# A change to a kernel

A Trainium2 kernel in raw Bass. Each change is traced through the code before it is run; then its result is given, and at the end why.

## The inputs

From the reference program:

~~~python
kernel_name = 'mk_dlrm_tower_d1_rec_r8_53da0d'
~~~

The reference program's inputs, by name, type and shape:

~~~text
dense_ctx: float32 [512, 16]
ids: int32 [512, 32]
tbl_0: float32 [1250, 32]
tbl_1: float32 [1250, 32]
tbl_2: float32 [125000, 32]
tbl_3: float32 [1250, 32]
tbl_4: float32 [12500, 32]
tbl_5: float32 [1250, 32]
tbl_6: float32 [1000, 32]
tbl_7: float32 [12500, 32]
tbl_8: float32 [12500, 32]
tbl_9: float32 [1250, 32]
tbl_10: float32 [1000, 32]
tbl_11: float32 [125000, 32]
tbl_12: float32 [12500, 32]
tbl_13: float32 [1250, 32]
tbl_14: float32 [1250, 32]
tbl_15: float32 [125000, 32]
tbl_16: float32 [125000, 32]
tbl_17: float32 [1000, 32]
tbl_18: float32 [1250, 32]
tbl_19: float32 [1250, 32]
tbl_20: float32 [1000, 32]
tbl_21: float32 [1000, 32]
tbl_22: float32 [1000, 32]
tbl_23: float32 [1000, 32]
tbl_24: float32 [12500, 32]
tbl_25: float32 [1000, 32]
tbl_26: float32 [1250, 32]
tbl_27: float32 [1000, 32]
tbl_28: float32 [1250, 32]
tbl_29: float32 [1250, 32]
tbl_30: float32 [1250, 32]
tbl_31: float32 [1000, 32]
W_top1: float32 [272, 512]
b_top1: float32 [512]
W_top2: float32 [512, 256]
b_top2: float32 [256]
W_top3: float32 [256, 1]
L0_rec_W0: float32 [1024, 128]
L0_rec_W1: float32 [4096, 128]
~~~

## The kernel

This version passes the check below.

~~~python
import concourse.bass as bass
from concourse import mybir
from contextlib import ExitStack
P = 128
F = 32
D = 32
C = 128
HALF = F // 2
QTR = F // 4
ROT = QTR // 2
EXT = QTR + ROT
QPAIRS = QTR * ROT
OWN = 2 * QPAIRS
PAIRS = OWN + QTR * QTR
Q = P // D
BB = P // Q
UB = 8
UNITS = BB // UB
GB = 4
QUARTER_OF_BLOCK = [0, 2, 1, 3]
BANK = 512
EMB_RING = 2
def build(nc, ids, tables, W0, W1, W_top1, b_top1, W_top2, b_top2, W_top3, dense, identity, out, scratch, scratch_q):
    fp32, i32 = mybir.dt.float32, mybir.dt.int32
    ALU, ACT = mybir.AluOpType, mybir.ActivationFunctionType
    B = ids.shape[0]
    TILES = B // P
    NX = dense.shape[1]
    H1, H2 = W_top1.shape[1], W_top2.shape[1]
    M1, M2 = H1 // P, H2 // P
    ctx = ExitStack()
    with ctx:
        def sb(name, shape, dt=fp32):
            return ctx.enter_context(nc.sbuf_tensor(name, shape, dt))
        def sem(name):
            return ctx.enter_context(nc.semaphore(name))
        def view(handle, offset, dims, part=None):
            whole = handle[tuple(slice(None) for _ in handle.shape)] if part is None else \
                handle[(slice(*part),) + tuple(slice(None) for _ in handle.shape[1:])]
            return bass.AP(whole.tensor, whole.offset + offset, [list(whole.ap[0])] + dims)
        idx = sb("idx", [P, TILES, F], i32)
        emb = sb("emb", [P, EMB_RING, F * D])
        ET = sb("ET", [P, 4, EXT, BB])
        z = sb("z", [P, 2, UB, 2 * PAIRS])
        z2 = sb("z2", [P, 2, UB, 2 * F])
        E = sb("E", [P, 2, UB, Q * F])
        T = sb("T", [P, 4 * HALF * P])
        TX, TOWN, TSG = 0, 2 * HALF * P, 3 * HALF * P
        VX = sb("VX", [P, 2, HALF, C])
        VO = sb("VO", [P, HALF, C])
        VS = sb("VS", [P, QTR, C])
        W0g = sb("W0g", [P, QTR, C])
        w1 = sb("w1", [P, F, C])
        w0T = sb("w0T", [P, F * F])
        w0x = sb("w0x", [P, 2, HALF, HALF])
        w0xq = sb("w0xq", [P, 2, 2, QTR, QTR])
        w0sym = sb("w0sym", [P, 4, QTR, EXT])
        w0pair = sb("w0pair", [P, 2, PAIRS])
        corrX = sb("corrX", [P, 2, 2, HALF, C])
        corrO = sb("corrO", [P, 2, HALF, C])
        corrS = sb("corrS", [P, QTR, C])
        ident = sb("ident", [P, P])
        dense_in = sb("dense_in", [P, TILES, NX])
        denseT = sb("denseT", [NX, B])
        wt3 = sb("wt3", [P, M2])
        bt1 = sb("bt1", [P, M1])
        bt2 = sb("bt2", [P, M2])
        x = sb("x", [P, 2, P])
        xd = sb("xd", [NX, P])
        yrow = sb("yrow", [1, B])
        w0 = view(corrX, 0, [[C, F * F // P], [1, C]])
        mlp_room = [0, 2 * M1, 3 * M1, 3 * M1 + M1 * M2, 4 * M1 + M1 * M2, 4 * M1 + M1 * M2 + M2]
        wt1, wt1d, wt2, h1, h2 = (w1[:, lo:hi, :] for lo, hi in zip(mlp_room, mlp_room[1:]))
        wt1 = wt1.rearrange("p (k m) c -> p k (m c)", k=2)
        wt1d = wt1d[0:NX, :, :].rearrange("p m c -> p (m c)")
        wt2 = wt2.rearrange("p (k m) c -> p k (m c)", k=M1)
        cross = T
        cross_q = view(corrX, 2 * HALF * C, [[1, 2 * QTR * C]])
        def bank(name):
            return ctx.enter_context(nc.psum_tensor(name, [P, BANK], fp32))
        pair_ps = [[bank(f"pair{s}_{c}") for c in range(2)] for s in range(2)]
        sg_ps = [bank(f"sg_{c}") for c in range(2)]
        acc_ps = bank("acc")
        hid_ps = bank("hid")
        setup_ps = [pair_ps[0][0], pair_ps[0][1], pair_ps[1][0], pair_ps[1][1], sg_ps[0], sg_ps[1]]
        last_h1_ps = [pair_ps[0][0], pair_ps[0][1], pair_ps[1][0], pair_ps[1][1]]
        last_h2_ps = sg_ps
        assert (M1, M2) == (len(last_h1_ps), len(last_h2_ps))
        def x_copy(s, c, col):
            return (view(T, TX + s * HALF * P + col, [[1, GB * Q], [P, HALF]], (0, PAIRS)),
                    view(pair_ps[s][c], (1 - s) * HALF, [[F, GB * Q], [1, HALF]], (0, PAIRS)))
        def own_copy(s, c, col):
            return (view(T, TOWN + col, [[1, GB * Q], [P, HALF]], (s * OWN, (s + 1) * OWN)),
                    view(pair_ps[s][c], s * HALF, [[F, GB * Q], [1, HALF]], (0, OWN)))
        def sg_copy(g, part, c, col):
            return (view(T, TSG + g * QTR * P + col, [[1, GB * Q], [P, QTR]], (64 * part, 64 * part + 64)),
                    view(sg_ps[c], part * QTR, [[HALF, GB * Q], [1, QTR]], (64 * g, 64 * g + 64)))
        ids_loaded = sem("ids_loaded")
        w0_loaded = sem("w0_loaded")
        ident_loaded = sem("ident_loaded")
        w1_loaded = [sem(f"w1_loaded{n}") for n in range(F * C // BANK)]
        dense_loaded = sem("dense_loaded")
        w0g_loaded = sem("w0g_loaded")
        mlp_loaded = sem("mlp_loaded")
        gathered = [[sem(f"gathered{i}_{g}") for g in range(4)] for i in range(EMB_RING)]
        setup_mm = sem("setup_mm")
        setup_act = sem("setup_act")
        setup_dve = sem("setup_dve")
        w0x_ready = sem("w0x_ready")
        w0sym_ready = sem("w0sym_ready")
        w0pair_ready = sem("w0pair_ready")
        corr_zero = sem("corr_zero")
        w0pair_zero = sem("w0pair_zero")
        E_zero = sem("E_zero")
        quarters_stored = [sem(f"quarters_stored{s}") for s in range(2)]
        half_stored = [sem(f"half_stored{s}") for s in range(2)]
        corrX_loaded = [sem(f"corrX_loaded{s}") for s in range(2)]
        corrO_loaded = sem("corrO_loaded")
        v_x = sem("v_x")
        vx1_first = sem("vx1_first")
        v_own = sem("v_own")
        v_squares = sem("v_squares")
        et_ready = sem("et_ready")
        z_ready = [sem(f"z_ready{s}") for s in range(2)]
        e_ready = sem("e_ready")
        t_formed = sem("t_formed")
        t_act = sem("t_act")
        t_dve = sem("t_dve")
        acc_ready = sem("acc_ready")
        x_ready = sem("x_ready")
        h1_mm = sem("h1_mm")
        h1_ready = sem("h1_ready")
        h2_mm = sem("h2_mm")
        h2_ready = sem("h2_ready")
        last_h1_mm = sem("last_h1_mm")
        last_h1_act = sem("last_h1_act")
        last_h1_dve = sem("last_h1_dve")
        last_h2_mm = sem("last_h2_mm")
        last_h2_act = sem("last_h2_act")
        last_h2_dve = sem("last_h2_dve")
        y_mm = sem("y_mm")
        y_ready = sem("y_ready")
        y_stored = sem("y_stored")
        WPB = BANK // C
        N_W0T = F * F // BANK
        N_CROSS = N_W0T
        QUARTER_BANKS = QTR // WPB
        CROSS_BANKS = QUARTER_BANKS + 2 * HALF // WPB
        N_X = N_CROSS + 2 * CROSS_BANKS
        N_OWN = N_X + 2 * HALF // WPB
        N_SQ = N_OWN + HALF // WPB
        N_DENSE = N_SQ + QTR // WPB
        N_SETUP = N_DENSE + 1
        def act_banks(n):
            return n if n > 1 else n + 1
        def cross_bank(s, r, w):
            return N_CROSS + s * CROSS_BANKS + r * (HALF // WPB) + w
        def quarter_bank(s, w):
            return cross_bank(s, 2, w)
        MLP_LOADS = 6
        STORES_QUARTER, STORES_HALF = 3, 8
        LOADS_QUARTER, LOADS_HALF = 3, 8
        block = ctx.enter_context(nc.Block())
        @block.sync
        def _(sp):
            sp.dma_start(idx[:, :, :], ids.rearrange("(t p) f -> p t f", p=P)).then_inc(ids_loaded, 16)
            sp.dma_start(w0[:, :, :], W0.rearrange("(t p) c -> p t c", p=P)).then_inc(w0_loaded, 16)
            sp.dma_start(ident[:, :], identity).then_inc(ident_loaded, 16)
            for n in range(F // WPB):
                sp.dma_start(w1[:, n * WPB:(n + 1) * WPB, :],
                             W1.rearrange("(h m) j -> m h j", m=C)[:, n * WPB:(n + 1) * WPB, :]).then_inc(w1_loaded[n], 16)
            for t in range(TILES):
                sp.dma_start(dense_in[:, t, :],
                             dense[t * P:(t + 1) * P, :].rearrange("(q b) n -> b q n", q=Q)).then_inc(dense_loaded, 16)
            for j, quarter in enumerate(QUARTER_OF_BLOCK):
                sp.dma_start(W0g[32 * j:32 * j + F, :, :],
                             W0.rearrange("(f h) c -> f h c", h=F)[:, quarter * QTR:(quarter + 1) * QTR, :])\
                  .then_inc(w0g_loaded, 16)
            def store(dst, src, stored):
                sp.dma_start(dst.rearrange("w o t j -> (o t) w j"), src).then_inc(stored, 16)
            def store_quarters(s):
                sp.wait_ge(setup_act, act_banks(quarter_bank(s, QUARTER_BANKS - 1)))
                for u in range(2):
                    cells, done = scratch_q[2 * s + u], quarters_stored[s]
                    src = cross_q[u * 64:(u + 1) * 64, s * QTR * C:(s + 1) * QTR * C].rearrange("p (w j) -> p w j", j=C)
                    store(cells[0:QTR, 0:QTR, :, :], src, done)
                    store(cells[QTR:EXT, 0:QTR, :, :], src[:, 0:ROT, :], done)
                    store(cells[0:QTR, QTR:EXT, :, :], src[0:ROT * QTR, :, :], done)
            def store_half(s, r):
                sp.wait_ge(setup_act, act_banks(cross_bank(s, r, HALF // WPB - 1)))
                cells, done = scratch[s], half_stored[s]
                src = cross[:, (s * 2 + r) * HALF * C:(s * 2 + r + 1) * HALF * C].rearrange("p (w j) -> p w j", j=C)
                o = r * EXT
                for u in range(2):
                    store(cells[u * EXT:u * EXT + QTR, o:o + QTR, :, :], src[:, u * QTR:(u + 1) * QTR, :], done)
                own = src[:, r * QTR:(r + 1) * QTR, :]
                store(cells[o + QTR:o + EXT, o:o + QTR, :, :], own[:, 0:ROT, :], done)
                store(cells[o:o + QTR, o + QTR:o + EXT, :, :], own[0:ROT * HALF, :, :], done)
            def load_rotations(dst, row, cells, off, so, sw, width, loaded):
                for which, step, rotations in ((0, so, ROT), (1, sw, ROT - 1)):
                    sp.dma_start(dst[row:row + rotations * QTR, which, :, :].rearrange("r t j -> r (t j)"),
                                 bass.AP(cells.tensor, off + step, [[step, rotations], [so + sw, QTR], [1, width]]))\
                      .then_inc(loaded, 16)
            def load_quarter(g):
                so, sw = QTR * C, EXT * QTR * C
                cells = scratch_q[g][:, :, :, :]
                other = (1 - g % 2) * QTR
                load_rotations(corrO[:, :, other:other + QTR, :], g * QPAIRS, cells, 0, so, sw, QTR * C, corrO_loaded)
                row = 32 * QUARTER_OF_BLOCK[g + 1 - 2 * (g % 2)] + g * QTR
                sp.dma_start(corrS[row:row + QTR, :, :].rearrange("r t j -> r (t j)"),
                             bass.AP(cells.tensor, 0, [[so + sw, QTR], [1, QTR * C]])).then_inc(corrO_loaded, 16)
            def load_half(s):
                so, sw = HALF * C, 2 * EXT * HALF * C
                cells = scratch[s][:, :, :, :]
                for u in range(2):
                    load_rotations(corrX[:, s, :, :, :], u * QPAIRS, cells, u * EXT * (so + sw), so, sw, HALF * C,
                                   corrX_loaded[s])
                for which, step_p, step_q in ((0, sw, so), (1, so, sw)):
                    sp.dma_start(corrX[OWN:PAIRS, s, which, :, :].rearrange("r t j -> r (t j)"),
                                 bass.AP(cells.tensor, EXT * step_q, [[step_p, QTR], [step_q, QTR], [1, HALF * C]]))\
                      .then_inc(corrX_loaded[s], 16)
                for v in range(2):
                    row = 32 * QUARTER_OF_BLOCK[2 * (1 - s) + v] + s * HALF
                    sp.dma_start(corrS[row:row + HALF, :, :].rearrange("r t j -> r (t j)"),
                                 bass.AP(cells.tensor, v * QTR * C, [[EXT * (so + sw), 2], [so + sw, QTR], [1, QTR * C]]))\
                      .then_inc(corrX_loaded[s], 16)
            store_half(0, 0)
            store_half(0, 1)
            store_quarters(0)
            store_half(1, 0)
            for g in range(4):
                sp.wait_ge(gathered[0][g], 16 * QTR)
            store_half(1, 1)
            sp.wait_ge(corr_zero, 3)
            sp.wait_ge(half_stored[0], 16 * STORES_HALF)
            load_half(0)
            store_quarters(1)
            sp.wait_ge(quarters_stored[0], 16 * 2 * STORES_QUARTER)
            load_quarter(0)
            load_quarter(1)
            sp.wait_ge(quarters_stored[1], 16 * 2 * STORES_QUARTER)
            load_quarter(2)
            load_quarter(3)
            sp.wait_ge(half_stored[1], 16 * STORES_HALF)
            load_half(1)
            sp.wait_ge(setup_mm, N_SETUP)
            sp.dma_start(wt1[:, :, :], W_top1[0:2 * C, :].rearrange("(k p) n -> p k n", p=P)).then_inc(mlp_loaded, 16)
            sp.dma_start(wt1d[:, :], W_top1[2 * C:2 * C + NX, :]).then_inc(mlp_loaded, 16)
            sp.dma_start(wt2[:, :, :], W_top2.rearrange("(k p) n -> p k n", p=P)).then_inc(mlp_loaded, 16)
            sp.dma_start(wt3[:, :], W_top3).then_inc(mlp_loaded, 16)
            sp.dma_start(bt1[:, :], b_top1).then_inc(mlp_loaded, 16)
            sp.dma_start(bt2[:, :], b_top2).then_inc(mlp_loaded, 16)
            sp.wait_ge(y_ready, TILES)
            sp.dma_start(out.rearrange("b o -> o b"), yrow[0:1, :]).then_inc(y_stored, 16)
            sp.wait_ge(y_stored, 16)
        @block.gpsimd
        def _(pool):
            pool.wait_ge(ids_loaded, 16)
            for t in range(TILES):
                if t >= EMB_RING:
                    pool.wait_ge(et_ready, 2 * (t - EMB_RING + 1))
                for f in range(F):
                    pool.indirect_dma_start(
                        out=emb[:, t % EMB_RING, f * D:(f + 1) * D], out_offset=None, in_=tables[f][:, :],
                        in_offset=bass.IndirectOffsetOnAxis(ap=idx[:, t, f:f + 1], axis=0),
                    ).then_inc(gathered[t % EMB_RING][f // QTR], 16)
                    if t == 1 and f == 3 * QTR - 1:
                        pool.wait_ge(setup_act, act_banks(N_SETUP - 1))
                        pool.wait_ge(corrX_loaded[1], 16 * LOADS_HALF)
                        nc.gpsimd.tensor_tensor(VX[:, 1, :, :], VX[:, 1, :, :], corrX[:, 1, 0, :, :], ALU.add)\
                          .then_inc(vx1_first, 1)
        @block.scalar
        def _(act):
            def setup_copy(n, dst, rows=P):
                act.wait_ge(setup_mm, n + 1)
                nc.scalar.copy(dst, setup_ps[n % 6][0:rows, :]).then_inc(setup_act, 1)
            def spread(u, ring):
                for q in range(Q):
                    lo, hi = q * D, (q + 1) * D
                    nc.scalar.copy(view(E, ring * UB * Q * F + q * F, [[Q * F, UB], [QTR, 4], [1, QTR]], (lo, hi)),
                                   view(ET, u * UB, [[1, UB], [EXT * BB, 4], [BB, QTR]], (lo, hi)))
                nc.scalar.copy(view(z2, ring * UB * 2 * F + F, [[2 * F, UB], [QTR, 4], [1, QTR]]),
                               view(ET, u * UB, [[1, UB], [EXT * BB, 4], [BB, QTR]])).then_inc(e_ready, 1)
            def empty(u, c, group):
                col = (u * UB + c * GB) * Q
                act.wait_ge(t_formed, group)
                for g in range(2):
                    for part in range(2):
                        nc.scalar.copy(*sg_copy(g, part, c, col))
                nc.scalar.copy(*own_copy(0, c, col))
                nc.scalar.copy(*x_copy(0, c, col)).then_inc(t_act, 1)
            def mlp_input(t, last=False):
                if not last:
                    nc.scalar.copy(xd[:, :], denseT[:, bass.ts(t, P)])
                act.wait_ge(acc_ready, t + 1)
                nc.scalar.copy(x[:, :, :], acc_ps[:, 0:2 * P].rearrange("p (k b) -> p k b", k=2)).then_inc(x_ready, 1)
            def mlp_hidden1(t):
                act.wait_ge(h1_mm, t + 1)
                for m in range(M1):
                    last = nc.scalar.activation(h1[:, m, :], hid_ps[:, m * P:(m + 1) * P], ACT.Relu, bias=bt1[:, m:m + 1])
                last.then_inc(h1_ready, 1)
            def mlp_hidden2(t):
                act.wait_ge(h2_mm, t + 1)
                for m in range(M2):
                    last = nc.scalar.activation(h2[:, m, :], hid_ps[:, m * P:(m + 1) * P], ACT.Relu, bias=bt2[:, m:m + 1])
                last.then_inc(h2_ready, 1)
            def mlp_output(t):
                act.wait_ge(y_mm, t + 1)
                nc.scalar.copy(yrow[0:1, bass.ts(t, P)].rearrange("o (q b) -> o b q", q=Q),
                               hid_ps[0:1, 0:P].rearrange("o (b q) -> o b q", q=Q)).then_inc(y_ready, 1)
            def tile(t, first):
                if not first:
                    act.wait_ge(et_ready, 2 * (t + 1))
                for u in range(UNITS):
                    if not (first and u < 2):
                        act.wait_ge(t_formed, 2 * (t * UNITS + u) - 2)
                    if not (first and u == 0):
                        spread(u, u % 2)
                    if first and u == 1:
                        for s in range(2):
                            act.wait_ge(half_stored[s], 16 * STORES_HALF)
                    if not first:
                        if u == 1:
                            mlp_input(t - 1)
                        if u == 3:
                            mlp_hidden1(t - 1)
                    if u >= 1:
                        for c in range(2):
                            empty(u - 1, c, 2 * (t * UNITS + u - 1) + c + 1)
                for c in range(2):
                    empty(UNITS - 1, c, 2 * (t * UNITS + UNITS - 1) + c + 1)
                if not first:
                    mlp_hidden2(t - 1)
                    mlp_output(t - 1)
            setup_copy(0, w0T[:, 0:BANK])
            for s in range(2):
                for r in range(2):
                    for w in range(HALF // WPB):
                        setup_copy(cross_bank(s, r, w), view(cross, (s * 2 + r) * HALF * C + w * BANK, [[1, BANK]]))
                for w in range(QUARTER_BANKS):
                    setup_copy(quarter_bank(s, w), cross_q[:, s * QTR * C + w * BANK:s * QTR * C + (w + 1) * BANK])
            for n in range(N_X, N_OWN):
                setup_copy(n, view(VX, (n - N_X) * BANK, [[1, BANK]]))
            for n in range(N_OWN, N_SQ):
                setup_copy(n, view(VO, (n - N_OWN) * BANK, [[1, BANK]]))
            act.wait_ge(E_zero, 1)
            act.wait_ge(et_ready, 2)
            spread(0, 0)
            for n in range(N_SQ, N_DENSE):
                setup_copy(n, view(VS, (n - N_SQ) * BANK, [[1, BANK]]))
            setup_copy(N_DENSE, denseT[:, :], NX)
            tile(0, True)
            act.wait_ge(mlp_loaded, 16 * MLP_LOADS)
            with act.Fori(1, TILES) as t:
                tile(t, False)
            mlp_input(TILES - 1, last=True)
            for m in range(0, M1, 2):
                act.wait_ge(last_h1_mm, m + 1)
                nc.scalar.activation(h1[:, m, :], last_h1_ps[m][:, 0:P], ACT.Relu, bias=bt1[:, m:m + 1])\
                  .then_inc(last_h1_act, 1)
            act.wait_ge(last_h2_mm, 1)
            nc.scalar.activation(h2[:, 0, :], last_h2_ps[0][:, 0:P], ACT.Relu, bias=bt2[:, 0:1]).then_inc(last_h2_act, 1)
            mlp_output(TILES - 1)
        @block.vector
        def _(dve):
            def correct_x(s, which):
                dve.wait_ge(corrX_loaded[s], 16 * LOADS_HALF)
                v = VX[:, s, :, :]
                nc.vector.tensor_tensor(v, v, corrX[:, s, which, :, :], ALU.add).then_inc(v_x, 1)
                dve.wait_ge(v_x, s + which + 1)
            def correct_own(which):
                dve.wait_ge(corrO_loaded, 16 * 4 * LOADS_QUARTER)
                nc.vector.tensor_tensor(VO[:, :, :], VO[:, :, :], corrO[:, which, :, :], ALU.add).then_inc(v_own, 1)
                dve.wait_ge(v_own, which + 1)
            def transpose_half(t, s, slot, gathers):
                for g in range(2 * s, 2 * s + 2):
                    dve.wait_ge(gathered[slot][g], gathers)
                    nc.vector.transpose(view(ET, g * EXT * BB, [[1, QTR * BB]]), emb[:, slot, g * QTR * D:(g + 1) * QTR * D])
                    last = nc.vector.transpose(view(ET, (g * EXT + QTR) * BB, [[1, ROT * BB]]),
                                               emb[:, slot, g * QTR * D:(g * QTR + ROT) * D])
                last.then_inc(et_ready, 1)
                dve.wait_ge(et_ready, 2 * t + s + 1)
            def products(u, ring, s):
                o, zo = u * UB, ring * UB * 2 * PAIRS + s * PAIRS
                for v in range(2):
                    eo = (2 * s + v) * EXT * BB + o
                    nc.vector.tensor_tensor(view(z, zo + v * QPAIRS, [[2 * PAIRS, UB], [QTR, ROT], [1, QTR]]),
                                            view(ET, eo, [[1, UB], [0, ROT], [BB, QTR]]),
                                            view(ET, eo + BB, [[1, UB], [BB, ROT], [BB, QTR]]), ALU.mult)
                eo = 2 * s * EXT * BB + o
                nc.vector.tensor_tensor(view(z, zo + OWN, [[2 * PAIRS, UB], [QTR, QTR], [1, QTR]]),
                                        view(ET, eo, [[1, UB], [BB, QTR], [0, QTR]]),
                                        view(ET, eo + EXT * BB, [[1, UB], [0, QTR], [BB, QTR]]), ALU.mult)
                e = view(ET, eo, [[1, UB], [EXT * BB, 2], [BB, QTR]])
                nc.vector.tensor_tensor(view(z2, ring * UB * 2 * F + s * HALF, [[2 * F, UB], [QTR, 2], [1, QTR]]),
                                        e, e, ALU.mult).then_inc(z_ready[s], 1)
            def empty(u, c, group):
                col = (u * UB + c * GB) * Q
                dve.wait_ge(t_formed, group)
                nc.vector.tensor_copy(*own_copy(1, c, col))
                nc.vector.tensor_copy(*x_copy(1, c, col)).then_inc(t_dve, 1)
            def tile(t, slot, gathers, first):
                if not first:
                    dve.wait_ge(e_ready, t * UNITS)
                for s in range(2):
                    transpose_half(t, s, slot, gathers)
                    for u in range(2):
                        if not first and s == 0:
                            dve.wait_ge(t_formed, 2 * (t * UNITS + u) - 2)
                        products(u, u, s)
                if first:
                    for s in range(2):
                        dve.wait_ge(half_stored[s], 16 * STORES_HALF)
                for u in range(UNITS):
                    if u >= 2:
                        dve.wait_ge(t_formed, 2 * (t * UNITS + u) - 2)
                        for s in range(2):
                            products(u, u % 2, s)
                    if u >= 1:
                        for c in range(2):
                            empty(u - 1, c, 2 * (t * UNITS + u - 1) + c + 1)
                            if first and u == UNITS - 1:
                                dve.wait_ge(setup_act, act_banks(N_SETUP - 1))
                                correct_x(0, c)
                for c in range(2):
                    empty(UNITS - 1, c, 2 * (t * UNITS + UNITS - 1) + c + 1)
                if first:
                    correct_own(0)
                    correct_own(1)
                    dve.wait_ge(vx1_first, 1)
                    correct_x(1, 1)
                    nc.vector.tensor_tensor(VS[:, :, :], VS[:, :, :], corrS[:, :, :], ALU.add).then_inc(v_squares, 1)
            nc.vector.memset(w0pair[:, :, :], 0.0).then_inc(w0pair_zero, 1)
            nc.vector.memset(E[:, :, :, :], 0.0).then_inc(E_zero, 1)
            dve.wait_ge(setup_mm, 2)
            nc.vector.tensor_copy(w0T[:, BANK:2 * BANK], setup_ps[1][:, :]).then_inc(setup_dve, 1)
            dve.wait_ge(setup_act, 1)
            dve.wait_ge(setup_dve, 1)
            for s in range(2):
                nc.vector.tensor_tensor(w0x[:, s, :, :],
                                        view(w0T, s * HALF * F + (1 - s) * HALF, [[F, HALF], [1, HALF]]),
                                        view(w0T, (1 - s) * HALF * F + s * HALF, [[1, HALF], [F, HALF]]), ALU.add)\
                  .then_inc(w0x_ready, 1)
            for u in range(2):
                last = nc.vector.tensor_tensor(
                    view(w0xq, u * QTR * QTR, [[2 * QTR * QTR, 2], [QTR, QTR], [1, QTR]]),
                    view(w0T, u * QTR * F + (1 - u) * QTR, [[HALF * (F + 1), 2], [F, QTR], [1, QTR]]),
                    view(w0T, (1 - u) * QTR * F + u * QTR, [[HALF * (F + 1), 2], [1, QTR], [F, QTR]]), ALU.add)
            last.then_inc(w0x_ready, 1)
            for q0, q1 in ((0, QTR), (QTR, EXT)):
                last = nc.vector.tensor_tensor(
                    view(w0sym, q0, [[QTR * EXT, 4], [EXT, QTR], [1, q1 - q0]]),
                    view(w0T, 0, [[QTR * (F + 1), 4], [F, QTR], [1, q1 - q0]]),
                    view(w0T, 0, [[QTR * (F + 1), 4], [1, QTR], [F, q1 - q0]]), ALU.add)
            last.then_inc(w0sym_ready, 1)
            dve.wait_ge(w0sym_ready, 1)
            dve.wait_ge(w0x_ready, 3)
            dve.wait_ge(w0pair_zero, 1)
            for s in range(2):
                nc.vector.tensor_copy(view(w0pair, s * PAIRS, [[QPAIRS, 2], [QTR, ROT - 1], [1, QTR]]),
                                      view(w0sym, 2 * s * QTR * EXT + 1, [[QTR * EXT, 2], [1, ROT - 1], [EXT + 1, QTR]]))
            nc.vector.tensor_copy(view(w0pair, QTR * (ROT - 1), [[PAIRS, 2], [QPAIRS, 2], [1, ROT]]),
                                  view(w0sym, ROT, [[2 * QTR * EXT, 2], [QTR * EXT, 2], [EXT + 1, ROT]]))
            nc.vector.tensor_copy(w0pair[:, :, OWN:PAIRS], view(w0xq, 0, [[2 * QTR * QTR, 2], [1, QTR * QTR]]))\
              .then_inc(w0pair_ready, 1)
            nc.vector.memset(corrX[0:OWN, :, 1, :, :], 0.0).then_inc(corr_zero, 1)
            nc.vector.memset(corrO[:, :, :, :], 0.0).then_inc(corr_zero, 1)
            nc.vector.memset(corrS[:, :, :], 0.0).then_inc(corr_zero, 1)
            tile(0, 0, 16 * QTR, True)
            tile(1, 1, 16 * QTR, False)
            with dve.Fori(1, TILES // EMB_RING) as i:
                for slot in range(EMB_RING):
                    tile(i * EMB_RING + slot, slot, (i + 1) * (16 * QTR), False)
            dve.wait_ge(mlp_loaded, 16 * MLP_LOADS)
            for m in range(1, M1, 2):
                dve.wait_ge(last_h1_mm, m + 1)
                nc.vector.tensor_scalar(h1[:, m, :], last_h1_ps[m][:, 0:P], bt1[:, m:m + 1], 0.0, ALU.add, ALU.max)\
                  .then_inc(last_h1_dve, 1)
            dve.wait_ge(last_h2_mm, 1)
            nc.vector.tensor_scalar(h2[:, 1, :], last_h2_ps[1][:, 0:P], bt2[:, 1:2], 0.0, ALU.add, ALU.max)\
              .then_inc(last_h2_dve, 1)
        @block.tensor
        def _(pe):
            def setup_bank(n):
                if n - 6 == 1:
                    pe.wait_ge(setup_dve, 1)
                elif n >= 6:
                    pe.wait_ge(setup_act, act_banks(n - 6))
                return setup_ps[n % 6]
            def w1_fields(h):
                return w1[:, h:h + WPB, :].rearrange("m w j -> m (w j)")
            def form(u, t, first):
                ring = u % 2
                for s in range(2):
                    pe.wait_ge(z_ready[s], t * UNITS + u + 1)
                pe.wait_ge(e_ready, t * UNITS + u + 1)
                for c in range(2):
                    if not (first and u == 0):
                        pe.wait_ge(t_act, 2 * (t * UNITS + u) + c - 1)
                        pe.wait_ge(t_dve, 2 * (t * UNITS + u) + c - 1)
                    for b in range(GB):
                        bb = c * GB + b
                        for s in range(2):
                            nc.tensor.matmul(pair_ps[s][c][0:PAIRS, b * Q * F:(b + 1) * Q * F],
                                             z[:, ring, bb, s * PAIRS:(s + 1) * PAIRS], E[:, ring, bb, :],
                                             start=True, stop=True)
                    for b in range(GB):
                        bb = c * GB + b
                        for g in range(2):
                            for half in range(2):
                                row = 32 * (2 * g + half)
                                last = nc.tensor.matmul(
                                    sg_ps[c][row:row + F, b * Q * HALF:(b + 1) * Q * HALF], z2[:, ring, bb, g * F:(g + 1) * F],
                                    view(E, (ring * UB + bb) * Q * F + half * HALF, [[F, Q], [1, HALF]]),
                                    start=True, stop=True)
                    last.then_inc(t_formed, 1)
            def contract(t, wait_v, between):
                def t_part(offset):
                    return view(T, offset, [[1, P]])
                out1, out2 = acc_ps[:, 0:P], acc_ps[:, P:2 * P]
                pe.wait_ge(t_act, 2 * UNITS * (t + 1))
                pe.wait_ge(t_dve, 2 * UNITS * (t + 1))
                if wait_v:
                    pe.wait_ge(w0g_loaded, 16 * 4)
                for h in range(QTR):
                    nc.tensor.matmul(out1, W0g[:, h, :], t_part(TSG + (QTR + h) * P), start=(h == 0), stop=(h == QTR - 1))
                def contract_x(s):
                    if wait_v:
                        pe.wait_ge(v_x, s + 2)
                    for h in range(HALF):
                        nc.tensor.matmul(out2, VX[:, s, h, :], t_part(TX + (s * HALF + h) * P),
                                         start=(s == 0 and h == 0), stop=False)
                contract_x(0)
                if between:
                    between()
                if wait_v:
                    pe.wait_ge(v_own, 2)
                for h in range(HALF):
                    nc.tensor.matmul(out2, VO[:, h, :], t_part(TOWN + h * P), start=False, stop=False)
                contract_x(1)
                if wait_v:
                    pe.wait_ge(v_squares, 1)
                for h in range(QTR):
                    last = nc.tensor.matmul(out2, VS[:, h, :], t_part(TSG + h * P), start=False, stop=(h == QTR - 1))
                last.then_inc(acc_ready, 1)
            def mlp1(t):
                pe.wait_ge(x_ready, t + 1)
                for m in range(M1):
                    o = hid_ps[:, m * P:(m + 1) * P]
                    for k in range(2):
                        nc.tensor.matmul(o, wt1[:, k, m * P:(m + 1) * P], x[:, k, :], start=(k == 0), stop=False)
                    last = nc.tensor.matmul(o, wt1d[:, m * P:(m + 1) * P], xd[:, :], start=False, stop=True)
                last.then_inc(h1_mm, 1)
            def mlp2(t):
                pe.wait_ge(h1_ready, t + 1)
                for m in range(M2):
                    for k in range(M1):
                        last = nc.tensor.matmul(hid_ps[:, m * P:(m + 1) * P], wt2[:, k, m * P:(m + 1) * P],
                                                h1[:, k, :], start=(k == 0), stop=(k == M1 - 1))
                last.then_inc(h2_mm, 1)
            def mlp3(t):
                pe.wait_ge(h2_ready, t + 1)
                for k in range(M2):
                    last = nc.tensor.matmul(hid_ps[0:1, 0:P], wt3[:, k:k + 1], h2[:, k, :], start=(k == 0), stop=(k == M2 - 1))
                last.then_inc(y_mm, 1)
            def last_mlp():
                t = TILES - 1
                for m in range(M1):
                    nc.tensor.matmul(last_h1_ps[m][:, 0:P], wt1d[:, m * P:(m + 1) * P], denseT[:, t * P:(t + 1) * P],
                                     start=True, stop=False)
                pe.wait_ge(x_ready, t + 1)
                for m in range(M1):
                    for k in range(2):
                        last = nc.tensor.matmul(last_h1_ps[m][:, 0:P], wt1[:, k, m * P:(m + 1) * P], x[:, k, :],
                                                start=False, stop=(k == 1))
                    last.then_inc(last_h1_mm, 1)
                for k in range(M1):
                    if k % 2 == 0:
                        pe.wait_ge(last_h1_act, k // 2 + 1)
                    else:
                        pe.wait_ge(last_h1_dve, k // 2 + 1)
                    for m in range(M2):
                        last = nc.tensor.matmul(last_h2_ps[m][:, 0:P], wt2[:, k, m * P:(m + 1) * P], h1[:, k, :],
                                                start=(k == 0), stop=(k == M1 - 1))
                last.then_inc(last_h2_mm, 1)
                pe.wait_ge(last_h2_act, 1)
                pe.wait_ge(last_h2_dve, 1)
                for k in range(M2):
                    last = nc.tensor.matmul(hid_ps[0:1, 0:P], wt3[:, k:k + 1], h2[:, k, :], start=(k == 0), stop=(k == M2 - 1))
                last.then_inc(y_mm, 1)
            pe.wait_ge(ident_loaded, 16)
            pe.wait_ge(w0_loaded, 16)
            for n in range(N_W0T):
                for i in range(BANK // P):
                    last = nc.tensor.transpose(setup_ps[n][:, i * P:(i + 1) * P], w0[:, n * (BANK // P) + i, :], ident[:, :])
                last.then_inc(setup_mm, 1)
            for s in range(2):
                pe.wait_ge(w0x_ready, s + 1)
                for r in range(2):
                    for w in range(HALF // WPB):
                        if r == 0:
                            pe.wait_ge(w1_loaded[s * (HALF // WPB) + w], 16)
                        nc.tensor.matmul(setup_bank(cross_bank(s, r, w))[:, :],
                                         w0x[:, s, r * QTR:(r + 1) * QTR, :].rearrange("m o t -> m (o t)"),
                                         w1_fields(s * HALF + w * WPB), start=True, stop=True).then_inc(setup_mm, 1)
                pe.wait_ge(w0x_ready, 3)
                for w in range(QUARTER_BANKS):
                    ps = setup_bank(quarter_bank(s, w))
                    for u in range(2):
                        last = nc.tensor.matmul(ps[64 * u:64 * u + 64, :], w0xq[:, s, u, :, :].rearrange("m o t -> m (o t)"),
                                                w1_fields((2 * s + u) * QTR + w * WPB), start=True, stop=True)
                    last.then_inc(setup_mm, 1)
            pe.wait_ge(w0pair_ready, 1)
            for s in range(2):
                for w in range(HALF // WPB):
                    nc.tensor.matmul(setup_bank(N_X + s * (HALF // WPB) + w)[:, :], w0pair[:, s, :],
                                     w1_fields((1 - s) * HALF + w * WPB), start=True, stop=True).then_inc(setup_mm, 1)
            for w in range(HALF // WPB):
                ps = setup_bank(N_OWN + w)
                for s in range(2):
                    last = nc.tensor.matmul(ps[s * OWN:(s + 1) * OWN, :], w0pair[:, s, 0:OWN],
                                            w1_fields(s * HALF + w * WPB), start=True, stop=True)
                last.then_inc(setup_mm, 1)
            for w in range(QTR // WPB):
                ps = setup_bank(N_SQ + w)
                for j, quarter in enumerate(QUARTER_OF_BLOCK):
                    last = nc.tensor.matmul(ps[32 * j:32 * j + F, :], w0T[:, 0:F * F:F + 1],
                                            w1_fields(quarter * QTR + w * WPB), start=True, stop=True)
                last.then_inc(setup_mm, 1)
            pe.wait_ge(dense_loaded, 16 * TILES)
            ps = setup_bank(N_DENSE)
            for t in range(TILES):
                last = nc.tensor.transpose(ps[0:NX, t * P:(t + 1) * P], dense_in[:, t, :], ident[:, :])
            last.then_inc(setup_mm, 1)
            pe.wait_ge(setup_act, act_banks(N_SETUP - 1))
            for u in range(UNITS):
                form(u, 0, True)
            contract(0, True, None)
            pe.wait_ge(mlp_loaded, 16 * MLP_LOADS)
            with pe.Fori(1, TILES) as t:
                form(0, t, False)
                form(1, t, False)
                mlp1(t - 1)
                form(2, t, False)
                form(3, t, False)
                mlp2(t - 1)
                contract(t, False, lambda: mlp3(t - 1))
            last_mlp()
def kernel(**inputs):
    import numpy as np
    import concourse.bacc as bacc
    from concourse.bass_utils import run_bass_kernel_spmd
    nc = bacc.Bacc("TRN2", target_bir_lowering=False, num_devices=1)
    arrays = {}
    def given(name, array):
        array = np.ascontiguousarray(array)
        arrays[name] = array
        return nc.dram_tensor(name, array.shape, mybir.dt.from_np(array.dtype), kind="ExternalInput").ap()
    ids = given("ids_in", inputs["ids"])
    tables = [given(f"tbl_{f}_in", inputs[f"tbl_{f}"]) for f in range(F)]
    by_partition = {name: np.asarray(inputs[name]).reshape(-1, P).T for name in ("b_top1", "b_top2", "W_top3")}
    args = [given(name + "_in", by_partition.get(name, inputs[name])) for name in
            ("L0_rec_W0", "L0_rec_W1", "W_top1", "b_top1", "W_top2", "b_top2", "W_top3", "dense_ctx")]
    identity = given("identity_in", np.eye(P, dtype=np.float32))
    out = nc.dram_tensor("out_y", (ids.shape[0], 1), mybir.dt.float32, kind="ExternalOutput").ap()
    scratch = [nc.dram_tensor(f"cross_scratch{s}", (2 * EXT, 2 * EXT, HALF, C), mybir.dt.float32, kind="Internal").ap()
               for s in range(2)]
    scratch_q = [nc.dram_tensor(f"cross_scratch_quarter{g}", (EXT, EXT, QTR, C), mybir.dt.float32, kind="Internal").ap()
                 for g in range(4)]
    build(nc, ids, tables, *args, identity, out, scratch, scratch_q)
    result = run_bass_kernel_spmd(nc, [arrays], core_ids=[0])
    return result.results[0]["out_y"]
~~~

## The check

Each version is built for the chip and then run in the instruction-level simulator with its race detector on. The run must end, and the outputs must be finite and agree with the reference within bounds. A version can fail by a data race, a semaphore race, a deadlock, NaN or inf, wrong values, a read of memory that it has not written, or a refusal by the build. The simulator fills memory that was never written with NaN and refuses most reads of bytes that still belong to an earlier tile. The race detector takes semaphore waits and drains, with what follows from them, as order. Queue order serves between TensorE's matmuls and transposes, except in the row-tile case below; on another engine it does not order a compute instruction's write after an earlier compute instruction's read, whatever the distance. It also counts as data races, when nothing orders them, two engines on one PSUM bank and 32-partition quadrant, reads included; two matmuls from different row tiles of one tiling mode into one bank and quadrant; and two Pool instructions in which different Q7 cores both read or both write the same 16 partitions, the cores being counted from each operand's start partition. A wait on an engine's compute instruction covers its earlier compute instructions. Most reads of SBUF or PSUM bytes last written under another tensor's name are refused, padding included.

## Change 1, to the kernel above

~~~diff
--- before.py
+++ after.py
@@ -235,14 +235,14 @@
             sp.wait_ge(half_stored[0], 16 * STORES_HALF)
             load_half(0)
             store_quarters(1)
+            sp.wait_ge(half_stored[1], 16 * STORES_HALF)
+            load_half(1)
             sp.wait_ge(quarters_stored[0], 16 * 2 * STORES_QUARTER)
             load_quarter(0)
             load_quarter(1)
             sp.wait_ge(quarters_stored[1], 16 * 2 * STORES_QUARTER)
             load_quarter(2)
             load_quarter(3)
-            sp.wait_ge(half_stored[1], 16 * STORES_HALF)
-            load_half(1)
             sp.wait_ge(setup_mm, N_SETUP)
             sp.dma_start(wt1[:, :, :], W_top1[0:2 * C, :].rearrange("(k p) n -> p k n", p=P)).then_inc(mlp_loaded, 16)
             sp.dma_start(wt1d[:, :], W_top1[2 * C:2 * C + NX, :]).then_inc(mlp_loaded, 16)
@@ -269,6 +269,10 @@
                         pool.wait_ge(corrX_loaded[1], 16 * LOADS_HALF)
                         nc.gpsimd.tensor_tensor(VX[:, 1, :, :], VX[:, 1, :, :], corrX[:, 1, 0, :, :], ALU.add)\
                           .then_inc(vx1_first, 1)
+                if t == 1:
+                    pool.wait_ge(corrX_loaded[0], 16 * LOADS_HALF)
+                    pool.wait_ge(corrO_loaded, 16 * 4 * LOADS_QUARTER)
+                    nc.gpsimd.tensor_tensor(VS[:, :, :], VS[:, :, :], corrS[:, :, :], ALU.add).then_inc(v_squares, 1)
         @block.scalar
         def _(act):
             def setup_copy(n, dst, rows=P):
@@ -279,8 +283,10 @@
                     lo, hi = q * D, (q + 1) * D
                     nc.scalar.copy(view(E, ring * UB * Q * F + q * F, [[Q * F, UB], [QTR, 4], [1, QTR]], (lo, hi)),
                                    view(ET, u * UB, [[1, UB], [EXT * BB, 4], [BB, QTR]], (lo, hi)))
-                nc.scalar.copy(view(z2, ring * UB * 2 * F + F, [[2 * F, UB], [QTR, 4], [1, QTR]]),
-                               view(ET, u * UB, [[1, UB], [EXT * BB, 4], [BB, QTR]])).then_inc(e_ready, 1)
+                e = view(ET, u * UB, [[1, UB], [EXT * BB, 4], [BB, QTR]])
+                nc.scalar.copy(view(z2, ring * UB * 2 * F + F, [[2 * F, UB], [QTR, 4], [1, QTR]]), e)
+                nc.scalar.activation(view(z2, ring * UB * 2 * F, [[2 * F, UB], [QTR, 4], [1, QTR]]), e, ACT.Square)\
+                  .then_inc(e_ready, 1)
             def empty(u, c, group):
                 col = (u * UB + c * GB) * Q
                 act.wait_ge(t_formed, group)
@@ -390,10 +396,8 @@
                 eo = 2 * s * EXT * BB + o
                 nc.vector.tensor_tensor(view(z, zo + OWN, [[2 * PAIRS, UB], [QTR, QTR], [1, QTR]]),
                                         view(ET, eo, [[1, UB], [BB, QTR], [0, QTR]]),
-                                        view(ET, eo + EXT * BB, [[1, UB], [0, QTR], [BB, QTR]]), ALU.mult)
-                e = view(ET, eo, [[1, UB], [EXT * BB, 2], [BB, QTR]])
-                nc.vector.tensor_tensor(view(z2, ring * UB * 2 * F + s * HALF, [[2 * F, UB], [QTR, 2], [1, QTR]]),
-                                        e, e, ALU.mult).then_inc(z_ready[s], 1)
+                                        view(ET, eo + EXT * BB, [[1, UB], [0, QTR], [BB, QTR]]), ALU.mult)\
+                  .then_inc(z_ready[s], 1)
             def empty(u, c, group):
                 col = (u * UB + c * GB) * Q
                 dve.wait_ge(t_formed, group)
@@ -425,11 +429,10 @@
                 for c in range(2):
                     empty(UNITS - 1, c, 2 * (t * UNITS + UNITS - 1) + c + 1)
                 if first:
+                    dve.wait_ge(vx1_first, 1)
+                    correct_x(1, 1)
                     correct_own(0)
                     correct_own(1)
-                    dve.wait_ge(vx1_first, 1)
-                    correct_x(1, 1)
-                    nc.vector.tensor_tensor(VS[:, :, :], VS[:, :, :], corrS[:, :, :], ALU.add).then_inc(v_squares, 1)
             nc.vector.memset(w0pair[:, :, :], 0.0).then_inc(w0pair_zero, 1)
             nc.vector.memset(E[:, :, :, :], 0.0).then_inc(E_zero, 1)
             dve.wait_ge(setup_mm, 2)
@@ -533,11 +536,11 @@
                 contract_x(0)
                 if between:
                     between()
+                contract_x(1)
                 if wait_v:
                     pe.wait_ge(v_own, 2)
                 for h in range(HALF):
                     nc.tensor.matmul(out2, VO[:, h, :], t_part(TOWN + h * P), start=False, stop=False)
-                contract_x(1)
                 if wait_v:
                     pe.wait_ge(v_squares, 1)
                 for h in range(QTR):
~~~

### Trace

1. The hunks in order.
- SP: `load_half(1)` with its `half_stored[1]` wait moves ahead of both `quarters_stored` waits. It touches corrX[:,1], corrS, scratch[1] and corrX_loaded[1].
- Pool: the VS += corrS add arrives after the t == 1 gathers. It waits on corrX_loaded[0] and corrO_loaded, and increments v_squares.
- ACT `spread`: a Square from ET into z2 columns 0:F, and e_ready moves onto it.
- DVE `products`: the z2 squares are gone, and z_ready[s] moves onto the last z product.
- DVE, end of tile 0: correct_x(1,1) goes before correct_own, and the VS add is gone.
- PE: contract_x(1) goes before the VO matmuls in acc_ps columns P:2P.

2. Sizes: QTR=8, ROT=4, QPAIRS=32, OWN=64, PAIRS=128, HALF=16, C=128. corrX is [P, 2, 2, 16, 128], so one s slab is 4096 elements and one `which` slab is 2048.

3. SP hunk: what shares memory with corrX[:,1]? `cross_q = view(corrX, 2 * HALF * C, [[1, 2 * QTR * C]])` starts at element 4096 and has length 2048. That is exactly corrX[:, 1, 0, :, :] on all 128 partitions. ACT writes it in `setup_copy(quarter_bank(s, w), cross_q[...])`, and `store_quarters(s)` reads it by DMA: s=0 reads elements 4096..5119, s=1 reads 5120..6143.

4. What does load_half(1) write? With s=1, `load_rotations(corrX[:, s, :, :, :], u * QPAIRS, ...)` for which=0 writes rows 0..31 and 32..63 of corrX[:,1,0], each row 2048 wide. The next loop with which=0 writes rows 64..127 of the same slab. So every byte of cross_q is overwritten.

5. What orders those writes after the store reads? The new SP order is: store_half(0,0), store_half(0,1), store_quarters(0), store_half(1,0), gathered waits, store_half(1,1), corr_zero wait, half_stored[0] wait, load_half(0), store_quarters(1), `sp.wait_ge(half_stored[1], 16 * STORES_HALF)`, load_half(1). The first quarters_stored wait comes after that.
half_stored[1] reaches 128 from the 4+4 stores of store_half(1,0) and store_half(1,1), whose sources are in T. The six DMAs of store_quarters(1) increment quarters_stored[1] and were issued after those stores. No half_stored value covers them.
The wait inside store_quarters(1) on setup_act covers only ACT's writing of cross_q, not the DMA reads.

6. Could the shared SP queue serve as order? The Trainium skill, in its DMA page, says completion is not FIFO per issuing engine and that nothing orders DMAs across the 16 SDMA engines; the completion semaphore is the order an author has. The load's source is scratch[1], not scratch_q, so no data dependence links it to the quarter stores either. In the old text, the quarters_stored[0] and quarters_stored[1] waits at 96 both stood before load_half(1). The read by `store(cells[0:QTR, 0:QTR, :, :], src, done)` of s=1 and the write by load_half(1) are therefore unordered, on the same bytes. store_quarters(0) is in the same position: its own counter is not waited on either.

7. Other targets of load_half(1): corrS rows are 32*QUARTER_OF_BLOCK[v]+16, giving 16..31 and 80..95. load_half(0) writes rows 32..47 and 96..111. The memset is covered by corr_zero 3, and the quarter loads use 8-row blocks: g=0 at 64, g=1 at 8, g=2 at 32*3+16=112, g=3 at 32+24=56. All are disjoint.

8. Pool hunk: VS was written by ACT copies, covered by the earlier `pool.wait_ge(setup_act, act_banks(N_SETUP - 1))` at t=1, f=23. corrS comes from corrX_loaded[1], waited at that same place, plus the two new waits. corrO_loaded at 16*4*3=192 matches four load_quarter calls of three. All operands are SBUF fp32 from partition 0. PE waits v_squares 1 before reading VS. Nothing here waits on PE's contraction, so no cycle forms.

9. Square hunk: z2 columns 0:32 for ring u%2 need old PE reads finished. ACT waits t_formed 2*(4t+u)-2 before spread; at t=0, u=2 that is 2, meaning unit 0 is fully formed. At t=1, u=0 the value is 6, which covers unit 2; t=3, u=3 gives 28, covering unit 13. At last u=3 the same formula covers u=1. PE waits e_ready t*4+u+1, which now covers both z2 parts. DVE's `e_ready, t * UNITS` before the transposes covers the Square's reads of ET. The pattern has three free dims, the same as the copy beside it, and column order g*8+i equals the former s*16 layout.

10. DVE hunk: v_x reaches 2 from correct_x(0,·), then 3 from correct_x(1,1), matching `pe.wait_ge(v_x, s + 2)` = 3. vx1_first guards VX[:,1]. In correct_own, `v_own` reaches 2 as before.

11. PE hunk: the start flag stays on contract_x(0), h=0, and stop on the VS group. Reordering the middle terms only changes rounding. T parts were all covered by t_act and t_dve at 8(t+1).

12. Weighing: the rest holds by the lines cited. The unordered pair on corrX[:,1,0] exists on every build, since it depends on missing waits and not on timing. Wrong stored quarters could follow, but the detector should name the pair first. The forecast is a data race between the store_quarters reads and the load_half(1) writes.

Verdict before the run: it fails with a data race (chance of passing: 3 in 100).

### Result

The version failed with a data race.

~~~text
RaceCondition: Single-core race (core 0)
WRITE(corrX) without proper synchronization with prior op READ(corrX) that updates quarters_stored1 to 16, but this WRITE only waited on quarters_stored1 >= 0. Both are SDMA packets (numbered per (queue, engine) ring, over the whole run, in the order their producers registered them): prior is packets on HWDGE queue of SP (qSPDynamicHW) engines 0,1,2,3,4,5,6,7,8,9,10,11,12,13,14,15 (#49 on engine 0); current is packets on HWDGE queue of SP (qSPDynamicHW) engines 0,1,2,3 (#55 on engine 0): the two DMAs spray these bytes over their engines differently (or the simulator does not know which engine  [cut]
Prior Instruction I-113 :  SP DMACopy wait:S[setup_act]>=21 out=[dt.float32@cross_scratch_quarter2_set:[[128, 64], [12288, 8], [1, 128]]] in=[dt.float32@corrX_set+5120:[[8192, 64], [128, 8], [1, 128]]] queue=qSPDynamicHW mode=Copy oob_is_err=True cce_op=AluOpType.bypass single_packet=False ant_dge_precooked=False  update:S[quarters_stored1]+=16
Current Instruction I-120 :  SP DMACopy wait:S[half_stored1]>=128 out=[dt.float32@corrX_set+4096:[[8192, 32], [1, 1], [1, 2048]]] in=[dt.float32@cross_scratch1_set+2048:[[2048, 4], [51200, 8], [1, 2048]]] queue=qSPDynamicHW mode=Copy oob_is_err=True cce_op=AluOpType.bypass single_packet=False ant_dge_precooked=False  update:S[corrX_loaded1]+=16
~~~

## Trying a fix

Steps 5 and 6 found this: I-113 is the first `store_quarters(1)` read, at corrX+5120; I-120 is `load_half(1)` writing from +4096, waiting only on half_stored1 >= 128. Both quarter counters must reach 96 before the load. The message is cut at the engine spread.

~~~diff
--- before.py
+++ after.py
@@ -237,9 +237,9 @@
             store_quarters(1)
             sp.wait_ge(half_stored[1], 16 * STORES_HALF)
+            sp.wait_ge(quarters_stored[0], 16 * 2 * STORES_QUARTER)
+            sp.wait_ge(quarters_stored[1], 16 * 2 * STORES_QUARTER)
             load_half(1)
-            sp.wait_ge(quarters_stored[0], 16 * 2 * STORES_QUARTER)
             load_quarter(0)
             load_quarter(1)
-            sp.wait_ge(quarters_stored[1], 16 * 2 * STORES_QUARTER)
             load_quarter(2)
             load_quarter(3)
~~~

Each `quarters_stored` counter reaches 96 only when all six of its stores have completed, so no read of `cross_q` remains open when `load_half(1)` writes. The load still precedes every quarter load. All twelve stores are issued before the waits, and their own `setup_act` waits are unchanged, so no cycle forms. The moved VS add and the Square were not reached with certainty by the failed run; steps 8 to 11 support them, leaving a small risk. Chance of passing: 92 in 100.

The patched version passed the check.

The pass confirms the ordering cure: both quarter-store counters are now waited for in full before `load_half(1)`, and it still precedes every quarter load. The statement above that both counters must reach 96 before that load is too strict: the reads of `store_quarters(0)` were already ordered by the `half_stored[1]` wait, and `quarters_stored[1]` was the missing one. `load_quarter(0)` stands behind the wait on `quarters_stored[0]` in any case, and it reads what those stores write. `load_quarter(0)` and `load_quarter(1)` give up their chance to be issued before the second group of quarter stores completes. The Pool, Square, DVE and PE hunks passed only together, so none is proven alone, and the patched version was not run on a chip.

## Why change 1 failed

The deciding rule is in the Trainium skill's DMA page: nothing orders DMAs across the 16 engines, so a read still in flight is closed off by its full completion semaphore. Before the change, both waits for 96 stood ahead of `load_half(1)` and protected the aliased slab. On a chip the load could overwrite bytes not yet read, and wrong quarters would reach scratch; not run.

The trace in hindsight. The forecast was right. Steps 3 to 5 decided it: the alias, the full overwrite, and a `half_stored[1]` wait that does not cover the stores of `store_quarters(1)`, which were issued after the half stores. Step 6 rejected queue order, as the message does.

Recounted and holding: the slab of 2048 elements, the s=1 read at 5120 to 6143, eight half stores for 128, 2*3*16 = 96, the `corrS` rows in step 7, `t_formed` 6 and 28 in step 9, and `v_x` reaching 3 in step 10.

Step 6 is false where it puts `store_quarters(0)` in the same position. Its DMAs were issued before the `store_half(1, ...)` DMAs on the same queue, and both groups, with 32, 64 or 128 rows on each side, spread over all 16 engines. Within one ring a later packet's write comes after an earlier packet's read, so `half_stored[1]` at 128 shows that the reads of `store_quarters(0)` are over. The message names only `quarters_stored1`. The Pool, Square, DVE and PE edits stand in the patched version, so its pass supports steps 8 to 11 for the simulator.

To carry over. When a DMA load is moved ahead of semaphore waits, look for views that alias its destination buffer, and check that every DMA that reads those bytes is ordered before the load, most plainly by a wait for its full completion semaphore. A wait on DMAs issued before that reader does not serve, nor does a shared issuing queue where the two DMAs spread the bytes over different engines. A full wait on a later DMA covers the earlier reads only on the rings that the later DMA also uses.
